# A change to a kernel

A Trainium2 kernel in raw Bass. Each change is traced through the code before it is run; then its result is given, and at the end why.

## The inputs

The reference program's inputs, by name, type and shape:

~~~text
x: float32 [16, 512, 128]
adj: int32 [16, 512, 512]
L0_gnn_W: float32 [128, 128]
L0_gnn_a: float32 [1, 256]
L1_gnn_W: float32 [128, 128]
L1_gnn_a: float32 [256, 1]
L2_gnn_W_w: float32 [128, 128]
L2_gnn_W_b: float32 [128]
L2_gnn_ai_w: float32 [1, 128]
L2_gnn_ai_b: float32 [1]
L2_gnn_aj_w: float32 [1, 128]
L2_gnn_aj_b: float32 [1]
L3_gnn_adj: float32 [1]
L3_gnn_weight: float32 [4, 128, 128]
L3_gnn_bias: float32 [128]
~~~

## The kernel

This version passes the check below. Parts that the changes do not touch are left out, as marked.

~~~python
from contextlib import ExitStack
import concourse.bass as bass
from concourse import mybir
F32 = mybir.dt.float32
BF16 = mybir.dt.bfloat16
I32 = mybir.dt.int32
ALU = mybir.AluOpType
ACT = mybir.ActivationFunctionType
AX = mybir.AxisListType
P = 128
G = 16
N = 512
D = 128
C = N // P
REL = 4
EPS = 1e-5
SLOPE = 0.2
# ... lines 18 to 30 stand in the diff
    return Item(n // G, n % G, n % G) if n >= 0 else None
def build(nc, x, adj, adj_rows, w_in, w_out, a_in, b2, ab2, w3, b3, out):
    ctx = ExitStack()
    with ctx:
        def sb(name, shape, dt=F32):
            return ctx.enter_context(nc.sbuf_tensor(name, shape, dt))
        def pb(name, shape, dt=F32):
            return ctx.enter_context(nc.psum_tensor(name, shape, dt))
        sems = {}
        def sem(name):
            if name not in sems:
                sems[name] = ctx.enter_context(nc.semaphore(name))
            return sems[name]
        X = sb("X", [P, G, C, D])
        MT = sb("MT", [P, G, C, N], BF16)
        adj_in = sb("adj_in", [P, C, N], I32)
        square_out = sb("square_out", [P, C * N], BF16)
        flag_sum = sb("flag_sum", [P, G, 1])
        empty_row = sb("empty_row", [P, G, C])
        empty_col = sb("empty_col", [P, G, C])
        x_cur = sb("x_cur", [P, C, D])
# ... lines 52 to 58 stand in the diff
        shifts = sb("shifts", [P, 2, 3])
        factors_raw = sb("factors_raw", [P, 2, 3, C])
        factors = sb("factors", [P, 2, 3, C])
        q_rows = sb("q_rows", [P, N])
        edge = sb("edge", [P, C, N])
        PT = sb("PT", [P, 2, C, N])
        col_tmp = sb("col_tmp", [P, 2, 5, C])
# ... lines 66 to 80 left out
        split = sb("split", [P, 4, 3, C, D], BF16)
        rest = sb("rest", [P, 2, C, D])
        ident = sb("ident", [P, P])
        ones_bf = sb("ones_bf", [P, 1], BF16)
# ... lines 85 to 90 left out
        wx = sb("wx", [P, 3, 130])
        w_back = sb("w_back", [P, 3, D])
        a_cols = sb("a_cols", [P, 3, 2])
        w_rel = sb("w_rel", [P, REL, D])
# ... lines 95 to 98 left out
        bias2_parts = sb("bias2_parts", [P, 130], BF16)
        rank_one = sb("rank_one", [P, 2, P], BF16)
        bias2_col = sb("bias2_col", [P, 1])
        bias3 = sb("bias3", [P, D])
        ab2_sb = sb("ab2_sb", [P, 2])
        shift_k = sb("shift_k", [P, 5])
        b2_a = sb("b2_a", [P, 2])
        floor_col = sb("floor_col", [P, 1])
# ... lines 107 to 119 stand in the diff
        def last_layers(attention_slot, relation_slot):
            def slot(at, n):
                if n < ATTENTION_END:
                    attention_slot(lambda k: at(k) if at(k) and at(k).l < LAYERS else None, n)
                relation_slot(lambda k: at(k) if at(k) and at(k).l == LAYERS else None, n)
            return slot
        def halves(it):
            return it.of_layer + (G if it.l == 2 else 0)
# ... lines 128 to 133 left out
        def _(sp):
            def load_x(it):
                sp.dma_start(X[:, it.g, :, :], x[it.g, :, :, :]).then_inc(sem(f"x_in{it.g}"), 16)
            for n in range(G):
                if n >= 2:
                    sp.wait_ge(sem(f"mask_in{n - 2}"), 16)
                load_x(item(n))
            sp.dma_start(w_rel[:, :, :], w3.rearrange("r d o -> d r o")).then_inc(sem("w_late"), 16)
            sp.dma_start(bias3[:, :], b3.partition_broadcast(P)).then_inc(sem("w_late"), 16)
            with sp.If(not_binary(sp)):
                sp.wait_ge(sem("out"), 16 * G)
                with sp.Fori(0, G) as g:
# ... lines 146 to 148 left out
                    sp.dma_start(X[:, g, :, :], x[g, :, :, :]).then_inc(sem("re_in"), 16)
                    sp.wait_ge(sem("re_x"), g * (LAYERS + 1) + (LAYERS + 1))
                    sp.dma_start(out[g, :, :, :], X[:, g, :, :]).then_inc(sem("re_out"), 16)
# ... lines 152 to 154 left out
        def _(pool):
# ... lines 156 to 163 left out
            def load_mask(it):
                pool.dma_start(MT[:, it.g, :, :], adj[it.g, :, :, :]).then_inc(sem(f"mask_in{it.g}"), 16)
            def mean(it):
                if it.l == 2:
                    if it.g >= 2:
                        pool.wait_ge(sem("y_lin"), it.of_layer - 2)
                elif it.g >= 2:
                    pool.wait_ge(sem("residual"), it.done - 2)
                pool.wait_ge(sem("h_mean"), halves(it))
# ... lines 173 to 179 stand in the diff
                if it.g >= 2:
                    pool.wait_ge(sem("y_sum"), it.done - 2)
                pool.wait_ge(sem(f"x_in{it.g}"), 16)
                pool.wait_ge(sem("mean_raw"), it.done)
                pool.tensor_tensor(residual[:, it.b, :, :], X[:, it.g, :, :], mean_term[:, it.b, :, :],
                                   ALU.add).then_inc(sem("residual"), 1)
            def scale_h(it):
# ... lines 187 to 189 left out
                else:
                    pool.wait_ge(sem("factors"), halves(it))
# ... lines 192 to 194 left out
                pool.tensor_tensor(h_scaled[:, it.b, :, first:1 + D], hx[:, it.r, :, first:1 + D],
                                   by.unsqueeze(2).broadcast_to([P, C, 1 + D - first]),
                                   ALU.mult).then_inc(sem("h_scaled"), 1)
            def find_rstd(it):
                pool.wait_ge(sem("mean_var"), it.done)
                pool.tensor_tensor(var_eps[:, it.b, :], mean_var[:, it.b, :, 1], eps_tile[:], ALU.add)\
                    .then_inc(sem("var_eps"), 1)
                pool.wait_ge(sem("var_eps"), it.done)
                pool.tensor_tensor(rstd[:, it.b, :], var_eps[:, it.b, :], neg_half[:], ALU.pow)\
                    .then_inc(sem("rstd"), 1)
            def find_offset(it):
                pool.tensor_tensor(neg_mean[:, it.b, :], mean_var[:, it.b, :, 0], minus_one[:], ALU.mult)\
                    .then_inc(sem("neg_mean"), 1)
                pool.wait_ge(sem("rstd"), it.done)
                pool.wait_ge(sem("neg_mean"), it.done)
                pool.tensor_tensor(offset[:, it.b, :], neg_mean[:, it.b, :], rstd[:, it.b, :], ALU.mult)\
                    .then_inc(sem("offset"), 1)
            def elu_low(it):
                pool.wait_ge(sem("elu_exp"), it.done - G)
                pool.tensor_tensor(elu_exp[:, :, :], elu_exp[:, :, :], X[:, it.g, :, :], ALU.add)\
                    .then_inc(sem("elu_low"), 1)
            def attention_slot(at, n):
                if at(8) and at(8).l == 0:
                    load_mask(at(8))
                if at(1) and at(1).l != 1:
# ... lines 220 to 237 stand in the diff
                if at(1):
                    it = at(1)
                    pool.wait_ge(sem("y_sum"), it.done - 2)
                    pool.wait_ge(sem("x_new"), it.done - G)
                    pool.tensor_tensor(residual[:, it.b, :, :], X[:, it.g, :, :],
                                       bias3[:, :].unsqueeze(1).broadcast_to([P, C, D]),
                                       ALU.add).then_inc(sem("residual"), 1)
                if at(-1):
                    find_rstd(at(-1))
                    find_offset(at(-1))
            def redo():
                with pool.Fori(0, G) as g:
                    for l in range(LAYERS):
# ... lines 251 to 257 left out
                        pool.tensor_copy(x_cur[:, :, :], X[:, g, :, :]).then_inc(sem("re_x_cur"), 1)
                        if l == 1:
                            pool.wait_ge(sem("re_rz"), k)
                            pool.tensor_tensor(h_scaled[:, 0, :, 1:1 + D], hx[:, 0, :, 1:1 + D],
                                               col_tmp[:, 0, RZ, :].unsqueeze(2).broadcast_to([P, C, D]),
                                               ALU.mult).then_inc(sem("re_scaled"), 1)
                        else:
                            pool.wait_ge(sem("re_terms"), k)
                            pool.tensor_tensor(h_scaled[:, 0, :, 0:1 + D], hx[:, 0, :, 0:1 + D],
                                               factors[:, 0, 2, :].unsqueeze(2).broadcast_to([P, C, 1 + D]),
                                               ALU.mult).then_inc(sem("re_scaled"), 1)
                            pool.wait_ge(sem("re_empty"), k_outer)
                            pool.tensor_tensor(mean_term[:, 0, :, :],
                                               h_mean[:, 0, :].unsqueeze(1).broadcast_to([P, C, D]),
                                               empty_row[:, 0, :].unsqueeze(2).broadcast_to([P, C, D]),
                                               ALU.mult).then_inc(sem("re_mean"), 1)
                        if l > 0:
                            settle(pool)
                            pool.wait_ge(sem("re_elu"), g * 2 + l)
                            pool.tensor_tensor(elu_exp[:, :, :], elu_exp[:, :, :], X[:, g, :, :], ALU.add)\
# ... lines 278 to 281 left out
                    pool.tensor_copy(x_cur[:, :, :], X[:, g, :, :]).then_inc(sem("re_x_cur"), 1)
                    pool.tensor_tensor(residual[:, 0, :, :], X[:, g, :, :],
                                       bias3[:, :].unsqueeze(1).broadcast_to([P, C, D]),
# ... lines 285 to 300 left out
            for g in range(8 + FIRST):
                load_mask(item(g))
# ... lines 303 to 308 left out
        def _(pe):
# ... lines 310 to 320 left out
            def next_transpose(it):
                if it.l > 0 or it.g >= 1:
                    pe.wait_ge(sem("xT"), it.done - 1)
                if it.l == 0:
                    pe.wait_ge(sem(f"x_in{it.g}"), 16)
                else:
                    pe.wait_ge(sem("x_new"), it.done - G)
# ... lines 328 to 345 stand in the diff
                if it.l > 0 or it.g >= 1:
                    pe.wait_ge(sem("hx"), it.done - 1)
                    pe.wait_ge(sem("smax"), it.done - 1)
# ... lines 349 to 360 stand in the diff
                pe.transpose(smax_ps, smax_own[:, it.b:it.b + 1].broadcast_to([P, P]), ident[:])\
                    .then_inc(sem("smax_ps"), 1)
            def spread_rows(it):
                if it.l == 1:
                    pe.wait_ge(sem("hx"), it.done)
                else:
                    pe.wait_ge(sem("factors"), halves(it))
                last = item(it.done - 2)
                if last and last.l == 1:
                    pe.wait_ge(sem("edge_lin"), last.of_layer * C)
                elif last:
                    pe.wait_ge(sem("PT"), last.done * C)
                for c in range(C):
                    col = hx[:, it.r, c, S1:S1 + 1] if it.l == 1 else factors[:, it.b, 0, c:c + 1]
                    last = pe.transpose(rows_ps[:, c * P:(c + 1) * P], col.broadcast_to([P, P]), ident[:])
                last.then_inc(sem("rows_ps"), 1)
            def attend(it):
                pe.wait_ge(sem("PT"), it.done * C)
                pe.wait_ge(sem("h_scaled"), it.done)
                first = 1 if it.l == 1 else 0
                for ic in range(C):
                    for jc in range(C):
                        last = pe.matmul(o_ps[it.b][:, ic, first:1 + D], PT[:, it.b, jc, ic * P:(ic + 1) * P],
                                         h_scaled[:, it.b, jc, first:1 + D], start=(jc == 0), stop=(jc == C - 1))
                last.then_inc(sem("att"), 1)
            def attention_slot(at, n):
                if at(1):
                    spread_rows(at(1))
                if at(2):
                    spread_max(at(2))
                if n == G + 2:
                    pe.wait_ge(sem("flag_own"), 1)
                    pe.wait_ge(sem("xT"), at(3).done)
                    pe.transpose(xT_ps[:, 0:P], flag_own[:, 0:1].broadcast_to([P, P]), ident[:])\
# ... lines 395 to 400 left out
                if n == -1:
                    pe.wait_ge(sem("b_in"), B_IN)
                    pe.matmul(o_ps[1][:, 0, 0:2], bias2_col[:, 0:1].broadcast_to([P, P]), a_cols[:, 2, :],
# ... lines 404 to 406 left out
            def gather(it):
                pe.wait_ge(sem("split"), it.of_layer)
                if it.g == 0:
                    pe.wait_ge(sem("xT"), G * LAYERS)
# ... lines 411 to 414 left out
                for jc in range(C):
                    for part in range(3):
                        last = pe.matmul(sums_ps[it.b][:], split[:, it.r, part, jc, :], MT[:, it.g, jc, :],
                                         start=(jc == 0 and part == 0), stop=(jc == C - 1 and part == 2))
                last.then_inc(sem("sums"), 1)
            def project_sum(it):
# ... lines 421 to 423 left out
                else:
                    pe.wait_ge(sem("y_sum"), it.done - 2)
                for c in range(C):
                    last = pe.matmul(o_ps[it.b][:, c, 1:1 + D], xT[:, it.b, c * P:(c + 1) * P], w_rel[:, 0, :],
# ... lines 428 to 434 left out
            def redo():
                with pe.Fori(0, G) as g:
                    for l in range(LAYERS):
# ... lines 438 to 444 left out
                        pe.transpose(smax_ps, smax_own[:, 0:1].broadcast_to([P, P]), ident[:])\
                            .then_inc(sem("re_max_ps"), 1)
                        pe.wait_ge(sem("re_terms"), k)
                        for c in range(C):
                            col = hx[:, 0, c, S1:S1 + 1] if l == 1 else factors[:, 0, 0, c:c + 1]
                            last = pe.transpose(rows_ps[:, c * P:(c + 1) * P], col.broadcast_to([P, P]), ident[:])
# ... lines 451 to 454 left out
                        for ic in range(C):
                            for jc in range(C):
                                last = pe.matmul(o_ps[0][:, ic, first:1 + D], PT[:, 0, jc, ic * P:(ic + 1) * P],
                                                 h_scaled[:, 0, jc, first:1 + D], start=(jc == 0), stop=(jc == C - 1))
                        last.then_inc(sem("re_att"), 1)
                    pe.wait_ge(sem("re_x_cur"), g * (LAYERS + 1) + (LAYERS + 1))
                    transpose_x(x_cur).then_inc(sem("re_xT_ps"), 1)
                    pe.wait_ge(sem("re_xT"), g * (LAYERS + 1) + (LAYERS + 1))
                    for r in range(REL):
# ... lines 464 to 470 stand in the diff
                        pe.wait_ge(sem("re_rel_mask"), g * REL + (r + 1))
                        for ic in range(C):
                            for jc in range(C):
                                for part in range(3):
                                    last = pe.matmul(o_ps[0][:, ic, 1:1 + D], MT[:, g, jc, ic * P:(ic + 1) * P],
                                                     split[:, 0, part, jc, :], start=(jc == 0 and part == 0),
                                                     stop=(jc == C - 1 and part == 2))
# ... lines 478 to 484 left out
        def _(act):
            act.dma_start(w_back[:, :, :], w_out).then_inc(sem("w_in"), 16)
            act.dma_start(a_cols[:, :, :], a_in).then_inc(sem("w_in"), 16)
            act.dma_start(wx[:, :, 0:D], w_in).then_inc(sem("w_in"), 16)
# ... lines 489 to 492 left out
            for l in range(LAYERS):
                last = act.copy(wx[:, l, D:D + 2], xT_ps[:, 2 * l:2 * l + 2])
            last.then_inc(sem("wa"), 1)
            act.wait_ge(sem("ones"), 1)
            def take_xT(it):
                act.wait_ge(sem("xT_ps"), it.done)
                if it.l > 0 or it.g >= 2:
                    act.wait_ge(sem("h_ps"), it.done - 2)
                extra = dict(accum_out=x_sum[:, it.b:it.b + 1]) if it.l in (0, 2) else {}
                act.activation(xT[:, it.b, :], xT_ps[:], ACT.Copy, **extra).then_inc(sem("xT"), 1)
# ... lines 503 to 514 stand in the diff
                    .then_inc(sem("shifts"), 1)
                act.wait_ge(sem("shifts"), it.done)
                if it.l > 0 or it.g >= 2:
                    act.wait_ge(sem("PT"), (it.done - 2) * C)
                    act.wait_ge(sem("h_scaled"), it.done - 2)
                raw = factors_raw[:, it.b, :, :]
                act.activation(raw[:, 0, :], hx[:, it.r, :, S1], ACT.Relu, scale=1 - SLOPE,
                               bias=shifts[:, it.b, 0:1])
                act.activation(raw[:, 1, :], hx[:, it.r, :, S2], ACT.Exp, scale=1 - SLOPE,
                               bias=shifts[:, it.b, 1:2])
                act.activation(raw[:, 2, :], hx[:, it.r, :, S2], ACT.Exp, scale=SLOPE,
                               bias=shifts[:, it.b, 2:3]).then_inc(sem("factors_raw"), 1)
                act.wait_ge(sem("factors_raw"), halves(it))
# ... lines 528 to 530 left out
            def column_exponents(it):
                act.wait_ge(sem("smax"), it.done)
                act.activation(shifts[:, it.b, 0:2], shift_k[:, 3:5], ACT.Copy, scale=smax[:, it.b:it.b + 1])\
                    .then_inc(sem("shifts"), 1)
                act.wait_ge(sem("shifts"), it.done)
                act.activation(col_tmp[:, it.b, EXPONENT, :], hx[:, it.r, :, S2], ACT.Relu, scale=1 - SLOPE,
                               bias=shifts[:, it.b, 0:1]).then_inc(sem("exponent"), 1)
            def take_rows(it):
# ... lines 539 to 541 left out
                act.activation(q_rows[:, :], rows_ps[:], ACT.Copy, scale=SLOPE).then_inc(sem("rows_taken"), 1)
# ... lines 543 to 549 left out
            def elu(it):
                if it.l > 1 or it.g >= 1:
                    act.wait_ge(sem("elu_exp"), it.done - (G + 1))
                if it.l == 1:
                    act.wait_ge(sem("att"), it.done)
                    lin_ps = o_ps[it.b][:, :, 1:1 + D]
# ... lines 556 to 561 left out
                if it.done > G + 1:
                    act.wait_ge(sem("y_sum"), it.done - 1)
# ... lines 564 to 566 left out
            def normalize(b, g, offset_sem, done, name):
                act.wait_ge(offset_sem, done)
                for c in range(C):
                    last = act.activation(X[:, g, c, :], y[:, b, c, :], ACT.Identity, bias=offset[:, b, c:c + 1],
                                          scale=rstd[:, b, c:c + 1])
                last.then_inc(sem(name), 1)
            def take_norm(it):
                normalize(it.b, it.g, sem("offset"), it.done, "x_new")
            def flag(it):
                act.wait_ge(sem(f"mask_in{it.g}"), 16)
                if it.g >= 1:
                    act.wait_ge(sem("flag_sum"), it.of_layer - 1)
                act.activation(square_out[:, :], MT[:, it.g, :, :].rearrange("p c i -> p (c i)"), ACT.Square,
                               bias=minus_half[:, 0:1], accum_out=flag_sum[:, it.g, :])\
                    .then_inc(sem("flag_sum"), 1)
            def attention_slot(at, n):
# ... lines 583 to 586 left out
                if at(1) and at(1).l == 1:
                    edges(at(1), (0, 1))
                if at(2) and at(2).l in (0, 2):
                    node_factors(at(2))
                if at(2) and at(2).l == 1:
                    column_exponents(at(2))
                if at(-1) and at(-1).l == 2:
# ... lines 594 to 603 stand in the diff
                    take_xT(at(4))
                if n == -1:
                    act.wait_ge(sem("b2_ps"), 1)
                    act.copy(b2_a[:, :], o_ps[1][:, 0, 0:2]).then_inc(sem("b2_a"), 1)
                if at(0) and at(0).l == 0:
                    flag(at(0))
            def relation_slot(at, n):
                if at(3):
                    it = at(3)
                    act.wait_ge(sem("split_rest"), it.of_layer)
                    act.copy(split[:, it.r, 1, :, :], rest[:, it.b, :, :]).then_inc(sem("split_mid"), 1)
                if at(4):
# ... lines 616 to 619 left out
                    act.copy(split[:, it.r, 0, :, :], X[:, it.g, :, :]).then_inc(sem("split_hi"), 1)
                if at(1):
# ... lines 622 to 625 left out
                    act.copy(xT[:, it.b, :], sums_ps[it.b][:]).then_inc(sem("sum_taken"), 1)
                if at(-2):
                    it = at(-2)
                    take_norm(it)
                    act.wait_ge(sem("x_new"), it.done)
                    act.dma_start(out[it.g, :, :, :], X[:, it.g, :, :]).then_inc(sem("out"), 16)
            def redo():
                with act.Fori(0, G) as g:
                    for l in range(LAYERS):
                        k = g * LAYERS + (l + 1)
                        act.wait_ge(sem("re_xT_ps"), g * (LAYERS + 1) + (l + 1))
                        act.activation(xT[:, 0, :], xT_ps[:], ACT.Copy, accum_out=x_sum[:, 0:1])\
# ... lines 638 to 646 stand in the diff
                                       scale=smax[:, 0:1]).then_inc(sem("re_shifts"), 1)
                        act.wait_ge(sem("re_shifts"), k)
                        if l == 1:
                            act.activation(col_tmp[:, 0, EXPONENT, :], hx[:, 0, :, S2], ACT.Relu, scale=1 - SLOPE,
                                           bias=shifts[:, 0, 0:1]).then_inc(sem("re_terms"), 1)
                            act.wait_ge(sem("re_rows"), k)
                            act.activation(q_rows[:, :], rows_ps[:], ACT.Copy, scale=SLOPE)\
# ... lines 654 to 658 left out
                        else:
                            raw = factors_raw[:, 0, :, :]
                            act.activation(raw[:, 0, :], hx[:, 0, :, S1], ACT.Relu, scale=1 - SLOPE,
                                           bias=shifts[:, 0, 0:1])
                            act.activation(raw[:, 1, :], hx[:, 0, :, S2], ACT.Exp, scale=1 - SLOPE,
                                           bias=shifts[:, 0, 1:2])
                            act.activation(raw[:, 2, :], hx[:, 0, :, S2], ACT.Exp, scale=SLOPE,
# ... lines 666 to 670 left out
                        if l > 0:
                            if l == 1:
                                act.wait_ge(sem("re_att"), k)
                                high = o_ps[0][:, :, 1:1 + D]
# ... lines 675 to 678 left out
                            act.wait_ge(sem("re_elu_arg"), g * 2 + l)
                            act.activation(elu_exp[:, :, :], elu_low_arg[:, :, :], ACT.Exp, scale=-1.0)\
                                .then_inc(sem("re_elu"), 1)
                        redo_norm(g, g * (LAYERS + 1) + (l + 1))
                    act.wait_ge(sem("re_xT_ps"), g * (LAYERS + 1) + (LAYERS + 1))
                    act.copy(xT[:, 0, :], xT_ps[:]).then_inc(sem("re_xT"), 1)
                    for r in range(REL):
# ... lines 686 to 692 stand in the diff
            def redo_norm(g, k):
                settle(act)
                act.wait_ge(sem("re_offset"), k)
                for c in range(C):
                    last = act.activation(X[:, g, c, :], y[:, 0, c, :], ACT.Identity, bias=offset[:, 0, c:c + 1],
                                          scale=rstd[:, 0, c:c + 1])
                last.then_inc(sem("re_x"), 1)
# ... lines 700 to 705 left out
        def _(dve):
            dve.memset(minus_half[:], -0.5)
            dve.memset(ones_bf[:], 1.0).then_inc(sem("ready"), 1)
            dve.memset(bias2_parts[:], 0.0)
            dve.memset(rank_one[:, 0, :], 1.0)
            dve.memset(rank_one[:, 1, :], float(N))
# ... lines 712 to 714 left out
            dve.memset(hx[:, :, :, 0:1], 1.0).then_inc(sem("ones"), 1)
            def split_bias2():
# ... lines 717 to 721 left out
                dve.tensor_copy(bias2_parts[0:1, :], bias2_hi[0:1, :])
                dve.tensor_tensor(bias2_rest[:, :], bias2[:, :], bias2_hi[:, :], ALU.subtract)\
                    .then_inc(sem("bias2"), 1)
                dve.wait_ge(sem("bias2"), 3)
                dve.tensor_copy(bias2_mid[:, :], bias2_rest[:, :]).then_inc(sem("bias2"), 1)
                dve.wait_ge(sem("bias2"), 4)
                dve.tensor_copy(bias2_parts[32:33, :], bias2_mid[32:33, :])
                dve.tensor_tensor(bias2_parts[64:65, :], bias2_rest[64:65, :], bias2_mid[64:65, :], ALU.subtract)\
# ... lines 730 to 738 stand in the diff
                s = S1 if it.l == 1 else S2
                dve.tensor_reduce(smax_own[:, it.b:it.b + 1], hx[:, it.r, :, s], AX.X, ALU.max)\
# ... lines 741 to 747 stand in the diff
                dve.scalar_tensor_tensor(out=t[:, BIAS, :], in0=t[:, EXPONENT, :], scalar=shifts[:, it.b, 1:2],
                                         in1=minus_full[:, it.g, :], op0=ALU.add, op1=ALU.mult)\
                    .then_inc(sem("col_bias"), 1)
                dve.wait_ge(sem("rows_taken"), it.of_layer)
                for c in range(C):
                    dve.scalar_tensor_tensor(out=edge[:, c, :], in0=rows_ps[:], scalar=t[:, R_EIGHTY, c:c + 1],
                                             in1=q_rows[:, :], op0=ALU.add, op1=ALU.max)\
                        .then_inc(sem("edge_lin"), 1)
            def weights(it, cs):
                if cs[0] == 0:
                    if it.l > 0 or it.g >= 2:
# ... lines 759 to 764 stand in the diff
                        dve.wait_ge(sem("edge"), it.g * C + (c + 1))
                        dve.scalar_tensor_tensor(out=PT[:, it.b, c, :], in0=m, scalar=empty_col[:, it.g, c:c + 1],
                                                 in1=edge[:, c, :], op0=ALU.max, op1=ALU.mult,
                                                 accum_out=col_tmp[:, it.b, Z, c:c + 1]).then_inc(sem("PT"), 1)
                    else:
                        extra = dict(accum_out=col_sum[:, it.b, c:c + 1]) if it.l == 0 else {}
# ... lines 771 to 773 left out
            def find_empty_columns(it):
                dve.wait_ge(sem("PT"), it.done * C)
                dve.tensor_scalar(empty_col[:, it.g, :], col_sum[:, it.b, :], 0.0, None, ALU.is_equal)\
                    .then_inc(sem("empty_col"), 1)
            def column_sums(it):
                dve.wait_ge(sem("PT"), it.done * C)
                z = col_tmp[:, it.b, Z, :]
                dve.tensor_scalar(z, z, TINY, None, ALU.max).then_inc(sem("z_col"), 1)
            def column_factors(it):
                dve.wait_ge(sem("z_col"), it.of_layer)
# ... lines 784 to 789 stand in the diff
                dve.wait_ge(sem("z_row"), halves(it))
                dve.reciprocal(rz_row[:, it.b, :], z_row[:, it.b, :]).then_inc(sem("rz_row"), 1)
            def take_out(it):
                o = o_ps[it.b]
                if it.l not in (0, 2):
                    dve.wait_ge(sem("att"), it.done)
                if it.l == 2:
                    dve.wait_ge(sem("y_sum"), it.done - 2)
                elif it.l > 0 or it.g >= 2:
                    dve.wait_ge(sem("x_new"), it.done - 2)
                if it.l in (0, 2):
                    dve.wait_ge(sem("rz_row"), halves(it))
                    if it.l == 0:
                        dve.wait_ge(sem("residual"), it.done)
                    else:
                        dve.wait_ge(sem("mean_raw"), halves(it))
                    add, to = (residual, y) if it.l == 0 else (mean_term, lin)
                    for c in range(C):
                        last = dve.scalar_tensor_tensor(out=to[:, it.b, c, :], in0=o[:, c, 1:1 + D],
                                                        scalar=rz_row[:, it.b, c:c + 1], in1=add[:, it.b, c, :],
                                                        op0=ALU.mult, op1=ALU.add)
                    last.then_inc(sem("y_sum" if it.l == 0 else "y_lin"), 1)
                else:
                    dve.wait_ge(sem("residual"), it.of_layer + G)
                    dve.tensor_tensor(y[:, it.b, :, :], o[:, :, 1:1 + D], residual[:, it.b, :, :],
                                      ALU.add).then_inc(sem("y_sum"), 1)
            def add_elu(it):
                dve.wait_ge(sem("elu_low"), it.done - G)
                dve.wait_ge(sem("x_new"), it.done - 2)
                high = o_ps[it.b][:, :, 1:1 + D] if it.l == 1 else lin[:, it.b, :, :]
                dve.scalar_tensor_tensor(out=y[:, it.b, :, :], in0=high, scalar=0.0,
                                         in1=elu_exp[:, :, :], op0=ALU.max, op1=ALU.add).then_inc(sem("y_sum"), 1)
# ... lines 822 to 832 left out
            def finish(it):
                if it.l > 0 or it.g >= 1:
                    dve.wait_ge(sem("mean_var"), it.done - 1)
                moments(it.b, sem("y_sum"), sem("stats"), it.done)
            def aggregate(it):
                mean_and_variance(it.b, sem("stats"), it.done, "mean_var")
            def attention_slot(at, n):
# ... lines 840 to 846 left out
                    split_bias2()
                if at(-1) and at(-1).l in (0, 2):
                    row_sums(at(-1))
                if at(2):
                    take_max(at(2))
                if at(-1) and at(-1).l in (0, 2):
# ... lines 853 to 870 stand in the diff
                if at(3):
# ... lines 872 to 878 stand in the diff
                if at(1) and at(1).l == 1:
                    column_factors(at(1))
                if n == G + 1:
                    dve.wait_ge(sem("flag_sum"), G)
                    dve.tensor_reduce(flag_own[:, 0:1], flag_sum[:, :, 0], AX.X, ALU.max).then_inc(sem("flag_own"), 1)
                    dve.wait_ge(sem("flag_ps"), 1)
                    dve.tensor_reduce(flag_own[:, 1:2], xT_ps[:, 0:P], AX.X, ALU.max).then_inc(sem("flag_max"), 1)
# ... lines 886 to 888 left out
            def relation_slot(at, n):
                if at(-1):
                    take_out(at(-1))
                    finish(at(-1))
                if at(3):
                    it = at(3)
                    dve.wait_ge(sem("split_mid"), it.of_layer)
                    dve.tensor_tensor(split[:, it.r, 2, :, :], rest[:, it.b, :, :], split[:, it.r, 1, :, :],
                                      ALU.subtract).then_inc(sem("split"), 1)
                if at(4):
                    it = at(4)
                    dve.wait_ge(sem("split_hi"), it.of_layer)
                    if it.g >= 2:
                        dve.wait_ge(sem("split"), it.of_layer - 2)
                    dve.tensor_tensor(rest[:, it.b, :, :], X[:, it.g, :, :], split[:, it.r, 0, :, :], ALU.subtract)\
# ... lines 904 to 906 left out
            def redo():
                dve.sem_inc(sem("re_adj_free"), 1)
                with dve.Fori(0, G) as g:
                    dve.wait_ge(sem("re_in"), g * 32 + 32)
                    for l in range(LAYERS):
                        k = g * LAYERS + (l + 1)
                        k_outer = g * 2 + (1 if l == 0 else 2)
                        if l == 0:
                            dve.tensor_scalar(MT[:, g, :, :], adj_in[:, :, :], 0, None, ALU.not_equal)\
                                .then_inc(sem("re_mask"), 1)
                            dve.wait_ge(sem("re_mask"), g * 2 + 1)
                        if l == 1:
# ... lines 919 to 922 left out
                            dve.tensor_scalar(MT[:, g, :, :], positive, 1.0, None, ALU.mult).then_inc(sem("re_positive"), 1)
                            dve.tensor_reduce(col_sum[:, 0, :], positive, AX.X, ALU.add)\
# ... lines 925 to 927 left out
                            dve.tensor_scalar(empty_col[:, 0, :], col_sum[:, 0, :], 0.0, None, ALU.is_equal)\
# ... lines 929 to 932 left out
                                .then_inc(sem("re_col_full"), 1)
                            dve.wait_ge(sem("re_col_full"), g + 1)
                        dve.wait_ge(sem("re_hx"), k)
                        if l == 1:
                            dve.tensor_scalar(col_tmp[:, 0, R_EIGHTY, :], hx[:, 0, :, S2], 1 - SLOPE, None,
                                              ALU.mult).then_inc(sem("re_r_eighty"), 1)
# ... lines 939 to 945 stand in the diff
                            dve.wait_ge(sem("re_rows"), k)
                            for c in range(C):
                                dve.scalar_tensor_tensor(out=PT[:, 0, c, :], in0=rows_ps[:],
                                                         scalar=factors[:, 0, 1, c:c + 1], in1=MT[:, g, c, :],
                                                         op0=ALU.max, op1=ALU.mult).then_inc(sem("re_PT"), 1)
                            dve.wait_ge(sem("re_att"), k)
                            dve.tensor_scalar(empty_row[:, 0, :], o_ps[0][:, :, 0], 0.0, None, ALU.is_equal)\
                                .then_inc(sem("re_empty"), 1)
                            dve.tensor_scalar(z_row[:, 0, :], o_ps[0][:, :, 0], TINY, None, ALU.max)\
# ... lines 955 to 959 left out
                            for c in range(C):
                                last = dve.scalar_tensor_tensor(out=lin[:, 0, c, :], in0=o_ps[0][:, c, 1:1 + D],
# ... lines 962 to 964 left out
                        if l == 0:
                            dve.wait_ge(sem("re_lin"), k_outer)
                            dve.tensor_tensor(y[:, 0, :, :], lin[:, 0, :, :], X[:, g, :, :], ALU.add)\
                                .then_inc(sem("re_y"), 1)
                        else:
                            dve.wait_ge(sem("re_elu_x"), g * 2 + l)
                            high = o_ps[0][:, :, 1:1 + D] if l == 1 else lin[:, 0, :, :]
                            dve.scalar_tensor_tensor(out=y[:, 0, :, :], in0=high, scalar=0.0, in1=elu_exp[:, :, :],
                                                     op0=ALU.max, op1=ALU.add).then_inc(sem("re_y"), 1)
                        redo_moments(g * (LAYERS + 1) + (l + 1))
                    for r in range(REL):
                        n = g * REL + (r + 1)
# ... lines 977 to 983 stand in the diff
                            .then_inc(sem("re_split"), 1)
                        dve.wait_ge(sem("re_rel_att"), n)
                        if r == 0:
                            dve.wait_ge(sem("re_residual"), g + 1)
                        else:
                            dve.wait_ge(sem("re_sum"), g * (REL - 1) + r)
                        dve.tensor_tensor(y[:, 0, :, :], o_ps[0][:, :, 1:1 + D],
# ... lines 991 to 995 left out
            def redo_columns(g, k):
# ... lines 997 to 1007 left out
                for c in range(C):
                    dve.wait_ge(sem("re_edge"), g * C + (c + 1))
                    dve.scalar_tensor_tensor(out=PT[:, 0, c, :], in0=MT[:, g, c, :], scalar=empty_col[:, 0, c:c + 1],
# ... lines 1011 to 1050 left out
~~~

## The check

Each version is built for the chip and then run in the instruction-level simulator with its race detector on. The run must end, and the outputs must be finite and agree with the reference within bounds. A version can fail by a data race, a semaphore race, a deadlock, NaN or inf, wrong values, a read of memory that it has not written, or a refusal by the build. The simulator fills memory that was never written with NaN and refuses most reads of bytes that still belong to an earlier tile. The race detector takes semaphore waits and drains, with what follows from them, as order. Queue order serves between TensorE's matmuls and transposes, except in the row-tile case below; on another engine it does not order a compute instruction's write after an earlier compute instruction's read, whatever the distance. It also counts as data races, when nothing orders them, two engines on one PSUM bank and 32-partition quadrant, reads included; two matmuls from different row tiles of one tiling mode into one bank and quadrant; and two Pool instructions in which different Q7 cores both read or both write the same 16 partitions, the cores being counted from each operand's start partition. A wait on an engine's compute instruction covers its earlier compute instructions. Most reads of SBUF or PSUM bytes last written under another tensor's name are refused, padding included.

## Change 1, to the kernel above

~~~diff
--- before.py
+++ after.py
@@ -18,13 +18,13 @@
 FLOOR = 1e-30
 TINY = 1e-37
 LAYERS = 3
-S1, S2, DEG = 129, 130, 131
+S1, S2 = 129, 130
 FIRST, ALL_STEPS = -4, 2 + G * (LAYERS + 1)
 LAST_ATTENTION, ATTENTION_END = G * LAYERS - 4, G * LAYERS + 3
 R_EIGHTY, EXPONENT, BIAS, Z, RZ = range(5)
 class Item:
     def __init__(self, l, g, r):
-        self.l, self.g, self.r, self.b = l, g, r % 4, r % 2
+        self.l, self.g, self.r, self.b, self.m = l, g, r % 4, r % 2, g % 8
         self.done = g + (G * l + 1)
         self.of_layer = g + 1
 def item(n):
@@ -52,7 +52,7 @@
         xT = sb("xT", [P, 2, N])
         x_sum = sb("x_sum", [P, 2])
         hx = sb("hx", [P, 4, C, 132])
-        h_mean = sb("h_mean", [P, 2, D])
+        h_mean = sb("h_mean", [P, 8, D])
         h_scaled = sb("h_scaled", [P, 2, C, 132])
         smax_own = sb("smax_own", [P, 2])
         smax = sb("smax", [P, 2])
@@ -107,13 +107,17 @@
         minus_full = sb("minus_full", [P, G, C])
         flag_int = sb("flag_int", [P, 1], I32)
         xT_ps = pb("xT_ps", [P, N])
-        h_ps = pb("h_ps", [P, C, 256])
+        h_ps = pb("h_ps", [P, 2, 512])
         rows_ps = pb("rows_ps", [P, N])
         o_ps = [pb(f"o_ps{b}", [P, C, 256]) for b in range(2)]
-        h_mean_ps = h_ps[:, 2:4, 132:196]
-        smax_ps = h_ps[:, 0:2, 132:196]
+        h_all_ps = h_ps[:, :, 0:260].rearrange("p k (c w) -> p k c w", c=2)
+        smax_ps, h_mean_ps = h_ps[:, 0, 260:260 + P], h_ps[:, 1, 260:260 + D]
+        def h_chunk_ps(c, width):
+            return h_ps[:, c // 2, (c % 2) * 130:(c % 2) * 130 + width]
         sums_ps = (xT_ps, rows_ps)
         block = ctx.enter_context(nc.Block())
+        def halves_of(chunks):
+            return chunks.rearrange("p (k c) w -> p k c w", k=2)
         def pipeline(slot, begin, end, items):
             for n in range(begin, end):
                 slot(lambda k, n=n: item(n + k) if n + k < items else None, n)
@@ -173,7 +177,7 @@
                 if it.l == 0:
                     pool.wait_ge(sem("empty_row"), it.of_layer)
                 pool.tensor_tensor(mean_term[:, it.b, :, :],
-                                   h_mean[:, it.b, :].unsqueeze(1).broadcast_to([P, C, D]),
+                                   h_mean[:, it.m, :].unsqueeze(1).broadcast_to([P, C, D]),
                                    empty_row[:, it.g, :].unsqueeze(2).broadcast_to([P, C, D]),
                                    ALU.mult).then_inc(sem("mean_raw"), 1)
             def add_residual(it):
@@ -220,18 +224,16 @@
                     scale_h(at(1))
                 if at(-1) and at(-1).l == 1:
                     elu_low(at(-1))
-                if at(1) and at(1).l != 1:
+                if at(-1) and at(-1).l == 0:
+                    mean(at(-1))
+                    add_residual(at(-1))
+                if at(1) and at(1).l == 2:
                     mean(at(1))
                 if at(-1) and at(-1).l == 2:
                     elu_low(at(-1))
-                if at(-2) and at(-2).l > 0:
+                if at(-2):
                     find_rstd(at(-2))
                     find_offset(at(-2))
-                if at(-1) and at(-1).l == 0:
-                    find_rstd(at(-1))
-                    find_offset(at(-1))
-                if at(1) and at(1).l == 0:
-                    add_residual(at(1))
                 if at(1) and at(1).l == 1:
                     scale_h(at(1))
             def relation_slot(at, n):
@@ -328,18 +330,17 @@
                 transpose_x(X[:, it.g, :, :]).then_inc(sem("xT_ps"), 1)
             def project_layer(l, b):
                 for c in range(C):
-                    last = pe.matmul(h_ps[:, c, 0:130], xT[:, b, c * P:(c + 1) * P], wx[:, l, :],
+                    last = pe.matmul(h_chunk_ps(c, 130), xT[:, b, c * P:(c + 1) * P], wx[:, l, :],
                                      start=True, stop=(l != 2))
                     if l == 2:
-                        last = pe.matmul(h_ps[:, c, 0:130], rank_one[0:65, 0, :], bias2_parts[0:65, :],
+                        last = pe.matmul(h_chunk_ps(c, 130), rank_one[0:65, 0, :], bias2_parts[0:65, :],
                                          start=False, stop=True)
                 if l in (0, 2):
-                    for e in range(2):
-                        last = pe.matmul(h_mean_ps[:, e, :], x_sum[:, b:b + 1].broadcast_to([P, P]),
-                                         wx[:, l, e * 64:(e + 1) * 64], start=True, stop=(l != 2))
-                        if l == 2:
-                            last = pe.matmul(h_mean_ps[:, e, :], rank_one[0:65, 1, :],
-                                             bias2_parts[0:65, e * 64:(e + 1) * 64], start=False, stop=True)
+                    last = pe.matmul(h_mean_ps, x_sum[:, b:b + 1].broadcast_to([P, P]), wx[:, l, 0:D],
+                                     start=True, stop=(l != 2))
+                    if l == 2:
+                        last = pe.matmul(h_mean_ps, rank_one[0:65, 1, :], bias2_parts[0:65, 0:D],
+                                         start=False, stop=True)
                 return last
             def project(it):
                 pe.wait_ge(sem("xT"), it.done)
@@ -349,12 +350,6 @@
                 if it.l == 2 and it.g == 0:
                     pe.wait_ge(sem("bias2_parts"), 1)
                 last = project_layer(it.l, it.b)
-                if it.l == 0:
-                    pe.wait_ge(sem(f"mask_in{it.g}"), 16)
-                    for ic in range(C):
-                        for jc in range(C):
-                            last = pe.matmul(h_ps[:, ic, 130:131], MT[:, it.g, jc, ic * P:(ic + 1) * P],
-                                             ones_bf[:, 0:1], start=(jc == 0), stop=(jc == C - 1))
                 last.then_inc(sem("h_ps"), 1)
             def spread_max(it):
                 pe.wait_ge(sem("smax_own"), it.done)
@@ -464,7 +459,7 @@
                         if r > 0:
                             pe.wait_ge(sem("re_split_rest"), g * REL + r)
                         for c in range(C):
-                            last = pe.matmul(h_ps[:, c, 0:D], xT[:, 0, c * P:(c + 1) * P], w_rel[:, r, :],
+                            last = pe.matmul(h_chunk_ps(c, D), xT[:, 0, c * P:(c + 1) * P], w_rel[:, r, :],
                                              start=True, stop=True)
                         last.then_inc(sem("re_rel_ps"), 1)
                         pe.wait_ge(sem("re_split"), g * REL + (r + 1))
@@ -503,12 +498,11 @@
             def take_h(it):
                 act.wait_ge(sem("h_ps"), it.done)
                 if it.l in (0, 2):
-                    if it.l > 0 or it.g >= 2:
-                        act.wait_ge(sem("mean_raw"), halves(it) - 2)
-                    act.activation(h_mean[:, it.b, :].rearrange("p (e d) -> p e d", e=2), h_mean_ps, ACT.Copy,
+                    if it.l > 0 or it.g >= 8:
+                        act.wait_ge(sem("mean_raw"), halves(it) - 8)
+                    act.activation(h_mean[:, it.m, :], h_mean_ps, ACT.Copy,
                                    scale=1.0 / N).then_inc(sem("h_mean"), 1)
-                width = 131 if it.l == 0 else 130
-                act.copy(hx[:, it.r, :, 1:1 + width], h_ps[:, :, 0:width]).then_inc(sem("hx"), 1)
+                act.copy(halves_of(hx[:, it.r, :, 1:131]), h_all_ps).then_inc(sem("hx"), 1)
             def node_factors(it):
                 act.wait_ge(sem("smax"), it.done)
                 act.activation(shifts[:, it.b, :], shift_k[:, 0:3], ACT.Copy, scale=smax[:, it.b:it.b + 1])\
@@ -594,10 +588,10 @@
                     elu(at(-1))
                 if at(1) and at(1).l == 1:
                     edges(at(1), (2, 3))
-                if at(-2) and at(-2).l < 2:
+                if at(-3) and at(-3).l != 1:
+                    take_norm(at(-3))
+                if at(-2) and at(-2).l == 1:
                     take_norm(at(-2))
-                if at(-3) and at(-3).l == 2:
-                    take_norm(at(-3))
                 if at(3):
                     take_h(at(3))
                 if at(4):
@@ -638,9 +632,9 @@
                             .then_inc(sem("re_xT"), 1)
                         act.wait_ge(sem("re_h_ps"), k)
                         if l != 1:
-                            act.activation(h_mean[:, 0, :].rearrange("p (e d) -> p e d", e=2), h_mean_ps, ACT.Copy,
+                            act.activation(h_mean[:, 0, :], h_mean_ps, ACT.Copy,
                                            scale=1.0 / N).then_inc(sem("re_h_mean"), 1)
-                        act.copy(hx[:, 0, :, 1:131], h_ps[:, :, 0:130]).then_inc(sem("re_hx"), 1)
+                        act.copy(halves_of(hx[:, 0, :, 1:131]), h_all_ps).then_inc(sem("re_hx"), 1)
                         act.wait_ge(sem("re_smax"), k)
                         k0 = 3 if l == 1 else 0
                         act.activation(shifts[:, 0, 0:3 if l != 1 else 2], shift_k[:, k0:5 if l == 1 else 3], ACT.Copy,
@@ -686,7 +680,7 @@
                         act.wait_ge(sem("re_rel_ps"), g * REL + (r + 1))
                         if r > 0:
                             act.wait_ge(sem("re_rel_att"), g * REL + r)
-                        act.copy(split[:, 0, 0, :, :], h_ps[:, :, 0:D]).then_inc(sem("re_split_hi"), 1)
+                        act.copy(halves_of(split[:, 0, 0, :, :]), h_all_ps[:, :, :, 0:D]).then_inc(sem("re_split_hi"), 1)
                         act.wait_ge(sem("re_split_rest"), g * REL + (r + 1))
                         act.copy(split[:, 0, 1, :, :], rest[:, 0, :, :]).then_inc(sem("re_split_mid"), 1)
                     redo_norm(g, g * (LAYERS + 1) + (LAYERS + 1))
@@ -730,9 +724,6 @@
                     .then_inc(sem("bias2_parts"), 1)
             def own_max(it):
                 dve.wait_ge(sem("hx"), it.done)
-                if it.l == 0:
-                    dve.tensor_scalar(empty_row[:, it.g, :], hx[:, it.r, :, DEG], 0.0, None, ALU.is_equal)\
-                        .then_inc(sem("empty_row"), 1)
                 if it.l == 1:
                     dve.tensor_scalar(col_tmp[:, it.b, R_EIGHTY, :], hx[:, it.r, :, S2], 1 - SLOPE, None,
                                       ALU.mult).then_inc(sem("r_eighty"), 1)
@@ -741,7 +732,7 @@
                     .then_inc(sem("smax_own"), 1)
             def take_max(it):
                 dve.wait_ge(sem("smax_ps"), it.done)
-                dve.tensor_reduce(smax[:, it.b:it.b + 1], smax_ps, AX.XY, ALU.max).then_inc(sem("smax"), 1)
+                dve.tensor_reduce(smax[:, it.b:it.b + 1], smax_ps, AX.X, ALU.max).then_inc(sem("smax"), 1)
             def column_terms(it):
                 t = col_tmp[:, it.b, :, :]
                 dve.wait_ge(sem("exponent"), it.of_layer)
@@ -759,6 +750,8 @@
                         dve.wait_ge(sem("att"), it.done - 2)
                     if it.l != 1:
                         dve.wait_ge(sem("rows_ps"), it.done)
+                    if it.l == 0:
+                        dve.wait_ge(sem(f"mask_in{it.g}"), 16)
                 for c in cs:
                     m = MT[:, it.g, c, :]
                     if it.l == 1:
@@ -784,6 +777,9 @@
                 dve.reciprocal(col_tmp[:, it.b, RZ, :], col_tmp[:, it.b, Z, :]).then_inc(sem("rz_col"), 1)
             def row_sums(it):
                 dve.wait_ge(sem("att"), it.done)
+                if it.l == 0:
+                    dve.tensor_scalar(empty_row[:, it.g, :], o_ps[it.b][:, :, 0], 0.0, None, ALU.is_equal)\
+                        .then_inc(sem("empty_row"), 1)
                 dve.tensor_scalar(z_row[:, it.b, :], o_ps[it.b][:, :, 0], TINY, None, ALU.max)\
                     .then_inc(sem("z_row"), 1)
             def row_factors(it):
@@ -853,18 +849,21 @@
                     row_factors(at(-1))
                 if at(1) and at(1).l == 1:
                     column_terms(at(1))
-                if at(-1) and at(-1).l != 1:
+                if at(-2) and at(-2).l == 0:
+                    take_out(at(-2))
+                if at(-1) and at(-1).l == 2:
                     take_out(at(-1))
                 if at(-2) and at(-2).l == 2:
                     add_elu(at(-2))
+                if at(-2) and at(-2).l != 1:
                     finish(at(-2))
                 if at(1):
                     weights(at(1), (0, 1))
-                if at(-2) and at(-2).l == 2:
+                if at(-2) and at(-2).l != 1:
                     aggregate(at(-2))
                 if at(-1) and at(-1).l == 1:
                     add_elu(at(-1))
-                if at(-1) and at(-1).l != 2:
+                if at(-1) and at(-1).l == 1:
                     finish(at(-1))
                 if at(1):
                     weights(at(1), (2, 3))
@@ -872,7 +871,7 @@
                     own_max(at(3))
                 if at(1) and at(1).l == 1:
                     column_sums(at(1))
-                if at(-1) and at(-1).l != 2:
+                if at(-1) and at(-1).l == 1:
                     aggregate(at(-1))
                 if at(1) and at(1).l == 0:
                     find_empty_columns(at(1))
@@ -939,7 +938,7 @@
                         dve.tensor_reduce(smax_own[:, 0:1], hx[:, 0, :, S1 if l == 1 else S2], AX.X, ALU.max)\
                             .then_inc(sem("re_own"), 1)
                         dve.wait_ge(sem("re_max_ps"), k)
-                        dve.tensor_reduce(smax[:, 0:1], smax_ps, AX.XY, ALU.max).then_inc(sem("re_smax"), 1)
+                        dve.tensor_reduce(smax[:, 0:1], smax_ps, AX.X, ALU.max).then_inc(sem("re_smax"), 1)
                         if l == 1:
                             redo_columns(g, k)
                         else:
@@ -977,7 +976,8 @@
                         dve.tensor_scalar(MT[:, g, :, :], adj_in[:, :, :], r + 1, None, ALU.is_equal)\
                             .then_inc(sem("re_rel_mask"), 1)
                         dve.wait_ge(sem("re_split_hi"), n)
-                        dve.tensor_tensor(rest[:, 0, :, :], h_ps[:, :, 0:D], split[:, 0, 0, :, :], ALU.subtract)\
+                        dve.tensor_tensor(halves_of(rest[:, 0, :, :]), h_all_ps[:, :, :, 0:D],
+                                          halves_of(split[:, 0, 0, :, :]), ALU.subtract)\
                             .then_inc(sem("re_split_rest"), 1)
                         dve.wait_ge(sem("re_split_mid"), n)
                         dve.tensor_tensor(split[:, 0, 2, :, :], rest[:, 0, :, :], split[:, 0, 1, :, :], ALU.subtract)\
~~~

### Trace

1. Hunks in order.
- Constants: `DEG` goes; `Item.m = g % 8` is new.
- `h_mean` grows from 2 to 8 slots.
- `h_ps` becomes [P,2,512], with views `h_all_ps`, `h_chunk_ps`, `smax_ps` and `h_mean_ps`; `halves_of` is a helper for the SBUF side.
- Pool `mean` reads `h_mean[:, it.m, :]`. In its slots, layer 0 `mean` and `add_residual` move from at(1) to at(-1), and layer 0 rstd/offset move from at(-1) to at(-2).
- PE `project_layer` uses the new views. The degree matmuls and their `mask_in` wait go. The redo relation matmul uses `h_chunk_ps`.
- ACT `take_h` waits for `mean_raw` minus 8 and copies 130 columns. Layer 0 `take_norm` moves from at(-2) to at(-3). The redo copies take the new views.
- DVE `empty_row` moves from `own_max` to `row_sums`. `smax` reduces over X. `weights` gains a `mask_in` wait. Layer 0 `take_out`, `finish` and `aggregate` move from at(-1) to at(-2). The redo subtract takes the new views.

2. Layout of `h_ps`. The old tensor was 4*256*4 = 4096 bytes and the new one is 2*512*4 = 4096, so two banks each way. Chunks 0 and 1 sit in bank 0 at columns 0:130 and 130:260, chunks 2 and 3 likewise in bank 1. `smax_ps` is bank 0, 260:388, and `h_mean_ps` is bank 1, 260:388. No overlap, all inside 512. The old `smax_ps` (chunks 0:2) was also in bank 0 and the old mean in bank 1.

3. Does `start=True` of chunk 1 spoil chunk 0? The Trainium skill's PSUM page says it clears the bank's written bits and not the data. In layer 2 each chunk runs its start=True matmul and then its start=False matmul before the next chunk starts, and the mean comes last. No group is open across a start.

4. Operands. `halves_of(hx[:, it.r, :, 1:131])` is [P,2,2,130] and so is `h_all_ps`. The redo's relation views of `h_ps` are [P,2,2,128] at pitch 130, written by `h_chunk_ps(c, D)`. Three free dimensions, one PSUM input in the subtract, and the bf16 side is in SBUF. `hx` column 131 is no longer written. The printed reads stop at column 130 (S2), and `DEG` has no printed reader left.

5. `h_mean` reuse. Layer 0, g=8 writes slot 0 after `mean_raw` >= 9-8 = 1, which is item 0's read. Layer 2, g=0 waits for 17-8 = 9, the count after layer 0, g=8, the slot's last user. In layer 0 slot n ACT takes item n+3 and wants `mean_raw` of n-5, which Pool issued in its slot n-4. Closed.

6. Mask. The removed PE wait served the degree matmuls. In layer 0, DVE `weights` reads MT after `mask_in{g}` >= 16, taken at cs[0]==0, so the call for chunks 2 and 3 follows it. Attention matmuls read PT, not MT.

7. `empty_row` value. For layer 0 `attend` has first = 0, so column 0 of `o_ps` is the weighted row sum; an empty row gives exact 0. The redo uses the same test. Pool `mean` waits `empty_row` >= g+1. DVE issues that at the start of slot n for item n-1, and Pool reads in slot n. No cycle there: `add_residual(n-1)` wants `y_sum` of n-3, which DVE makes in slot n-1.

8. `z_row` and `rz_row`. `row_sums(n)` in DVE slot n+1 rewrites `z_row[b]`. The reciprocal of n-2 was waited for by `take_out(n-2)` in slot n. `row_factors(n)` rewrites `rz_row[b]`, read by `take_out(n-2)`; `finish(n-2)` in slot n is handed the `y_sum` semaphore with that item's count. The wait inside `moments` is left out.

9. Layer turn 0 to 1. DVE slot 17 runs `take_out(15)`, `finish(15)`, then `aggregate(15)`, `add_elu(16)`, `finish(16)`. Counts 16 and 17 of `y_sum` come in order. ACT slot 18 runs `take_norm(15)` before `take_norm(16)`. `add_elu(16)` wants `x_new` >= 15, item 14, taken in ACT slot 17 from Pool slot 16. No cycle.

10. `o_ps`. `attend(it)` writes `o_ps[it.b]`, last holding item it-2. Its only waits are `pe.wait_ge(sem("PT"), it.done * C)` and `pe.wait_ge(sem("h_scaled"), it.done)`. Does either cover the DVE read in `take_out(it-2)`?
 Before the change, DVE slot n-1 ran `take_out(at(-1))`, item n-2, and then `weights(at(1))`, item n. PT(n) therefore covered that read. Layer 1 keeps this shape: `add_elu(at(-1))` comes before `weights(at(1), (2, 3))`.

11. After the change, take items 2 and 4, both b = 0. DVE slot 3 runs `take_out(1)` and then `weights(4)`, completing `PT` = 5*4 = 20. `take_out(2)` comes in DVE slot 4, after `weights(4)`. So PT >= 20 does not cover the read of `o_ps[0]` for item 2.
 `h_scaled` of item 4 comes from Pool slot 3, at its head, before `mean(2)` and `add_residual(2)` of that same slot. The earlier Pool slot 2 waits through `find_rstd(0)` on DVE work for item 0. It does not cover `take_out(2)` either.

12. Could another PE wait ahead of `attend(4)` cover it? The call of `attend` is in the lines left out after line 395. If it is at(0), PE slot 4 has first waited for `factors` of item 5, PT of item 4 and `smax_own` of item 6. The last is from `own_max(at(3))` in DVE slot 3, still before `take_out(2)`. The `smax` wait in `project(7)` is met by `take_max(6)` in DVE slot 4, ahead of `take_out(2)` there. An attend one slot later, at(-1) after `spread_max`, would get cover: PE slot 5 waits `smax_own` of item 7 from the end of DVE slot 4. The placement cannot be read. The printed order of DVE work before `weights`, and `row_sums(at(-1))` opening its slot on `att`, fit at(0).

13. Size of the window at at(0). `take_out(2)` also waits `residual` of item 2, which needs `empty_row`, the mean term and the add on Pool. `attend(4)` needs only PT 20 and its scaled rows. The PE may write the bank while or before DVE reads it. Middle trip: `attend(10)` against `take_out(8)` is alike. Last trip: `attend(16)` of layer 1 against `take_out(14)` is alike; `attend(17)` against `take_out(15)` too. The PSUM page asks for a semaphore guard by bank and quadrant; none is printed.

14. Ranking. Layout, mean slots, mask and counters close. The open item is `take_out` of layer 0 moved behind the `weights` whose PT count licensed reuse of `o_ps`. It first arises at items 0 and 2, long before any wrong output is compared. The forecast is a data race on `o_ps`, with the hidden position of `attend` as the remaining doubt.

Verdict before the run: it fails with a data race (chance of passing: 24 in 100).

### Result

The version failed with a data race.

~~~text
PsumBankConflict: PSUM bank conflict (core 0): PE WRITE(o_ps0) and the earlier DVE READ(o_ps0) both use PSUM bank 4, partitions 0-31, and nothing orders them: the earlier instruction is DVE instruction #52 and engine PE is only synchronized with DVE instructions through #49.
Prior Instruction I-5883 : DVE TensorScalarPtr out=[dt.float32@y_set+128:[[1024, 128], [1, 128]]] in=[dt.float32@o_ps0_set+257:[[1024, 128], [1, 128]], dt.float32@rz_row_set+1:[[8, 128], [1, 1]], dt.float32@residual_set+128:[[1024, 128], [1, 128]]] op0=AluOpType.mult reverse0=False op1=AluOpType.add reverse1=False apply_transpose=False is_tensor_scalar_addr=False is_scalar_tensor_tensor=True is_tensor_tensor_scan=False negate_second_output=False 
Current Instruction I-1381 :  PE Matmult wait:S[h_scaled]>=3 out=[dt.float32@o_ps0_set:[[1024, 128], [1, 129]]] in=[dt.float32@h_scaled_set:[[1056, 128], [1, 129]], dt.float32@PT_set:[[4096, 128], [1, 128]]] start_tensor_calc=True stop_tensor_calc=False tile_size=(128, 128) tile_position=(0, 0) 
~~~

## Trying a fix

Steps 10 and 11 found this fault. It shows already at items 0 and 2: `h_scaled` >= 3 marks `attend(2)`, and DVE #52 is chunk 1 of `take_out(0)` on `o_ps0`, past #49. A repair must make `attend` wait for the layer 0 reader's `y_sum` count.

~~~diff
--- before.py
+++ after.py
@@ -373,4 +373,7 @@
                 pe.wait_ge(sem("PT"), it.done * C)
                 pe.wait_ge(sem("h_scaled"), it.done)
+                last = item(it.done - 3)
+                if last and last.l == 0:
+                    pe.wait_ge(sem("y_sum"), last.done)
                 first = 1 if it.l == 1 else 0
                 for ic in range(C):
~~~

`last` is the bank's previous item, and `y_sum` at its count follows all four reads of `take_out`. Items 16 and 17 are included; later items keep their `PT` cover. The new risk is a deadlock: `take_out(n-2)` in DVE slot n needs `smax_ps` of n+2, which `spread_max` likely issues before `attend(n)`, and Pool and ACT work of slot n-1. No printed cycle arises. A hidden second race is the larger doubt. Chance of passing: 83 in 100.

The patched version passed the check.

The run confirms that the `y_sum` wait orders `attend` after the layer 0 reads and closes no deadlock cycle; the patched version was not run on a chip. It cures the fault: the change's later `take_out` stays, and only the unordered access to `o_ps` goes. A wait on `y_sum` is not the only repair, although the first paragraph says "must": a wait in `attend` on the increment of a later DVE compute instruction that does not itself depend on this `attend` would order it too. No other printed place shows the slip. The forecast's order of `spread_max` before `attend` rested on left-out lines.

## Why change 1 failed

The deciding rule is the check's bank and quadrant rule, which the Trainium skill's PSUM page also states for silicon: a TensorE write and a VectorE read of one bank and quadrant at the same time raise `PSUM_COLLISION` and can spoil the read. With no order between them, the matmul can also overwrite unread sums. A chip would be exposed too. Before the change, DVE program order protected these lines, since `take_out(at(-1))` ran ahead of the `weights` that `PT` counts.

The trace in hindsight. Steps 10 and 11 decided it. Step 11 works through a later pair of items; the message names the pair that step 14 gives as the first. Steps 12 and 13 rested on the left-out call of `attend`, with at(0) inferred. The message shows that no PE wait ahead of that matmul covers the read, but does not print the call's place. The patched version keeps the layout, mean slots, mask wait and `empty_row` move, so steps 2 to 9 met no objection in that simulator run. Step 14 named no second fault, and the patched run showed none.

To carry over. When a read of a reused buffer moves later on its engine, check whether the waits before the next write of that buffer were covering it only through an instruction that used to follow the read.
